# A change to a kernel

A Trainium2 kernel in raw Bass. Each change is traced through the code before it is run; then its result is given, and at the end why.

## The reference

~~~python
import numpy as np
import jax
import jax.numpy as jnp
def _softmax(x, axis=-1):
    return jax.nn.softmax(x, axis=axis)
def _gelu(x):
    return jax.nn.gelu(x, approximate=True)
def _silu(x):
    return jax.nn.silu(x)
def _sigmoid(x):
    return jax.nn.sigmoid(x)
def _layernorm(x, axis=-1, eps=1e-05):
    m = jnp.mean(x, axis=axis, keepdims=True)
    v = jnp.var(x, axis=axis, keepdims=True)
    return (x - m) / jnp.sqrt(v + eps)
def _scatter_add(tgt, idx, src, axis=0):
    return tgt.at[idx].add(src)
def _segment_sum(src, seg, n):
    return jax.ops.segment_sum(src, seg, n)
kernel_name = 'mk_adj_resnorm_d1_adj_r2_a5696c'
def setup_inputs(seed: int=0):
    np.random.seed(seed)
    _w = jnp.asarray
    def _rec_inputs():
        import jax
        import jax.numpy as jnp
        _gk = jax.random.key(seed)
        x = -0.0005207 + 1.001 * jax.random.normal(jax.random.fold_in(_gk, 1), (4096, 128), jnp.float32)
        _a = jax.random.bernoulli(jax.random.fold_in(_gk, 2), 0.000488281, (4096, 4096))
        _a = jnp.logical_or(_a, jnp.swapaxes(_a, -1, -2))
        _a = jnp.logical_or(_a, jnp.eye(4096, dtype=bool))
        _af = _a.astype(jnp.float32)
        _af = _af * jax.random.uniform(jax.random.fold_in(_gk, 3), (4096, 4096), jnp.float32, 0.05, 5.41998)
        adj = _af
        return (x, adj)
    x, adj = _rec_inputs()
    def _L0_gnn_setup():
        import jax, jax.numpy as jnp
        import numpy as np
        N = 4096
        C = 128
        key = jax.random.key(seed)
        k1, k2, k3 = jax.random.split(key, 3)
        x = jax.random.normal(k1, (N, C), dtype=jnp.float32)
        evals = jax.random.uniform(k2, (N,), dtype=jnp.float32)
        evecs = jax.random.normal(k3, (N, N), dtype=jnp.float32)
        t = jnp.ones((1,), dtype=jnp.float32)
        return {'x': x, 'evals': evals, 'evecs': evecs, 't': t}
    _L0_gnn_all = _L0_gnn_setup()
    _L0_gnn_in = {k: v for k, v in _L0_gnn_all.items() if k in ('evals', 't')}
    del _L0_gnn_all
    return {'x': x, 'adj': adj, 'L0_gnn_evals': _L0_gnn_in['evals'], 'L0_gnn_t': _L0_gnn_in['t']}
def reference(x, adj, L0_gnn_evals, L0_gnn_t):
    import jax
    import jax.numpy as jnp
    def _L0_gnn_ref(x, evals, evecs, t):
        import jax, jax.numpy as jnp
        import numpy as np
        N = 4096
        C = 128
        t_eff = jnp.clip(t[0], 1e-08, None)
        x_spec = jnp.einsum('nk,nc->kc', evecs, x)
        coefs = jnp.exp(-evals * t_eff)[:, None]
        out = jnp.einsum('nk,kc->nc', evecs, coefs * x_spec)
        return out
    x = _layernorm(x + _L0_gnn_ref(x, L0_gnn_evals, adj, L0_gnn_t), axis=-1)
    return x
_drawn_inputs = setup_inputs
def setup_inputs(seed=0):
    import zlib
    import numpy as np
    out = dict(_drawn_inputs(seed))
    spreads = {}
    factors = {}
    for name, (base, spread) in spreads.items():
        noise = np.random.default_rng([zlib.crc32(name.encode()), seed]).standard_normal(out[name].shape)
        drawn = base * np.exp(spread * noise) if base else spread * noise
        out[name] = jnp.asarray(drawn.astype(out[name].dtype))
    for name, factor in factors.items():
        out[name] = (out[name] * factor).astype(out[name].dtype)
    return out
~~~

## The kernel

This version passes the check below.

~~~python
from contextlib import ExitStack
import concourse.bass as bass
from concourse import mybir
F32 = mybir.dt.float32
F32R = mybir.dt.float32r
ALU = mybir.AluOpType
ACT = mybir.ActivationFunctionType
P = 128
Q = 32
W = 512
U = W // P
BUFFERS = 4
KEPT = 8
PASSING = 2
TURN = 16
EPS = 1e-5
T_MIN = 1e-8
def heat_layernorm(nc: bass.Bass, x: bass.AP, adj: bass.AP, evals: bass.AP, t: bass.AP, out: bass.AP):
    N, C = x.shape
    G = N // W
    B = N // W
    GROUPS = B * G
    TILES = GROUPS * U
    LAG = G + 1
    KT = N // P
    TURNS = (GROUPS - LAG) // TURN
    TT = TURN * U
    LEAD = LAG * U
    TAIL = TILES - LEAD
    assert C == P and N % W == 0 and TURN == 2 * G == 2 * KEPT and B % 2 == 0 and LAG % 2 == 1
    def rows(a, g):
        if g % 2 == 0:
            return a.rearrange("(g p u) c -> g p u c", p=P, u=U)[g]
        return a.rearrange("(g u p) c -> g p u c", p=P, u=U)[g]
    adj_by_quadrant = adj.rearrange("(g m r) k -> g r m k", r=Q, m=W // Q)
    with ExitStack() as ctx:
        def sb(name, shape, dt=F32):
            return ctx.enter_context(nc.sbuf_tensor(name, shape, dt))
        def sem(name):
            return ctx.enter_context(nc.semaphore(name))
        kept = sb("kept", [P, KEPT, U, W])
        passing = sb("passing", [P, PASSING, U, W])
        again = sb("again", [P, PASSING, W // Q, P])
        turned = sb("turned", [P, U, W])
        x_hi = sb("x_hi", [P, G, U, C], F32R)
        x_lo = sb("x_lo", [P, G, U, C], F32R)
        acc = sb("acc", [P, G, W])
        a_hi = sb("a_hi", [P, BUFFERS, W], F32R)
        a_lo = sb("a_lo", [P, BUFFERS, W], F32R)
        at_hi = sb("at_hi", [P, BUFFERS, W], F32R)
        at_lo = sb("at_lo", [P, BUFFERS, W], F32R)
        y_sb = sb("y_sb", [P, 2, W])
        s_hi = sb("s_hi", [P, 2, 2, U, C], F32R)
        s_lo = sb("s_lo", [P, 2, 2, U, C], F32R)
        ident = sb("ident", [P, P])
        evals_sb = sb("evals_sb", [KT, 2, P])
        t_sb = sb("t_sb", [KT, 1])
        neg_t = sb("neg_t", [KT, 1])
        coef_rows = sb("coef_rows", [KT, 2, P])
        coef = sb("coef", [P, 2, KT])
        eps_sb = sb("eps_sb", [P, 1])
        stats = sb("stats", [P, U, 6])
        mean_var = sb("mean_var", [P, 2, U, 2])
        std = sb("std", [P, 2, U])
        rstd = sb("rstd", [P, 2, U])
        shift = sb("shift", [P, 2, U])
        y_ps = ctx.enter_context(nc.psum_tensor("y_ps", [P, 2, W], F32))
        o_ps = ctx.enter_context(nc.psum_tensor("o_ps", [P, 2, W], F32))
        at_ps = ctx.enter_context(nc.psum_tensor("at_ps", [P, U, W], F32))
        x_loaded = [sem(f"x_loaded{g}") for g in range(G)]
        kept_loaded = [sem(f"kept_loaded{k}") for k in range(KEPT)]
        passing_loaded = [sem(f"passing_loaded{k}") for k in range(PASSING)]
        again_loaded = [sem(f"again_loaded{k}") for k in range(PASSING)]
        spectrum_loaded = sem("spectrum_loaded")
        out_stored = sem("out_stored")
        ident_zeroed = sem("ident_zeroed")
        ident_ready = sem("ident_ready")
        t_ready = sem("t_ready")
        eps_ready = sem("eps_ready")
        coef_rows_ready = sem("coef_rows_ready")
        coef_transposed = sem("coef_transposed")
        coef_ready = sem("coef_ready")
        x_hi_ready = sem("x_hi_ready")
        x_lo_ready = sem("x_lo_ready")
        x_transposed = sem("x_transposed")
        a_hi_ready = sem("a_hi_ready")
        a_lo_ready_dve = sem("a_lo_ready_dve")
        a_lo_ready_pool = sem("a_lo_ready_pool")
        first_done = sem("first_done")
        at_transposed = sem("at_transposed")
        at_turned = sem("at_turned")
        at_hi_ready = sem("at_hi_ready")
        at_lo_ready_dve = sem("at_lo_ready_dve")
        at_lo_ready_pool = sem("at_lo_ready_pool")
        second_done = sem("second_done")
        acc_written = sem("acc_written")
        y_copied = sem("y_copied")
        y_transposed = sem("y_transposed")
        s_scaled = sem("s_scaled")
        s_hi_ready = sem("s_hi_ready")
        s_ready = sem("s_ready")
        rows_transposed = sem("rows_transposed")
        stats_ready = sem("stats_ready")
        mean_var_ready = sem("mean_var_ready")
        std_ready = sem("std_ready")
        rstd_ready = sem("rstd_ready")
        shift_ready = sem("shift_ready")
        rows_ready = sem("rows_ready")
        def adj_tile(n):
            i = n // U
            return kept[:, i // 2 % KEPT, n % U] if i % 2 == 0 else passing[:, i // 2 % PASSING, n % U]
        def own(m):
            return m // U // 2 * U + m % U + 1
        def odd(m):
            return m // U % 2 == 1
        def on_pool(m):
            return m >= TAIL and odd(m)
        def pool_count(m):
            return sum(on_pool(k) for k in range(TAIL, m + 1))
        def at_tile(m):
            return turned[:, m % U] if on_pool(m) else at_ps[:, m % U]
        def finished(i):
            return i - LAG - 1 - (GROUPS - G)
        def s_made(i):
            return [(i // G - 1, i % G)] if i % G < 2 and G <= i <= GROUPS + 1 else []
        out_rows = [kept[:, 0:2].rearrange("p k u w -> p (k u) w")[:, g] for g in range(G)]
        block = ctx.enter_context(nc.Block())
        @block.sync
        def _(sp):
            def load_kept(i, turn=0):
                sp.dma_start(kept[:, i // 2 % KEPT], rows(adj, i % G)[:, :, bass.ts(turn * 2 + i // G, W)]
                             ).then_inc(kept_loaded[i // 2 % KEPT], 16)
            def load_passing(i, turn=0):
                sp.dma_start(passing[:, i // 2 % PASSING], rows(adj, i % G)[:, :, bass.ts(turn * 2 + i // G, W)]
                             ).then_inc(passing_loaded[i // 2 % PASSING], 16)
            def load_again(j, turn=0):
                for b in range(U):
                    columns = bass.ds(turn * (2 * W) + (j // G * W + b * P), P)
                    sp.dma_start(again[b * Q:(b + 1) * Q, j // 2 % PASSING], adj_by_quadrant[j % G, :, :, columns]
                                 ).then_inc(again_loaded[j // 2 % PASSING], 16)
            def step(i, turn=0):
                j = i - LAG
                if i % 2 == 1:
                    if 0 <= j and i + 7 < GROUPS:
                        sp.wait_ge(at_transposed, turn * (TT // 2) + own(j * U + U - 1))
                        load_kept(i + 7, turn)
                    if i + 4 < GROUPS:
                        sp.wait_ge(first_done, turn * TT + (i + 1) * U)
                        load_passing(i + 4, turn)
                elif 0 <= j and j + 4 < GROUPS:
                    sp.wait_ge(at_turned, turn * (TT // 2) + own(j * U + U - 1))
                    load_again(j + 4, turn)
            for i in range(LAG + 6):
                if i < G:
                    sp.dma_start(acc[:, i].rearrange("p (u c) -> p u c", u=U), rows(x, i)).then_inc(x_loaded[i], 16)
                if i % 2 == 0:
                    load_kept(i)
                elif i < 4:
                    load_passing(i)
                elif i <= LAG + 2:
                    step(i - 4)
                if i == LAG + 1:
                    load_again(1)
                if i == LAG + 3:
                    load_again(3)
            with sp.Fori(0, TURNS) as turn:
                for i in range(LAG, LAG + TURN):
                    step(i, turn)
            for i in range(LAG + TURNS * TURN, GROUPS + LAG):
                step(i)
            for g in range(G):
                sp.wait_ge(rows_ready, U * (g + 1))
                sp.dma_start(rows(out, g), out_rows[g].rearrange("p (u c) -> p u c", u=U)).then_inc(out_stored, 16)
            sp.wait_ge(out_stored, 16 * G)
        @block.gpsimd
        def _(pool):
            pool.memset(ident[:], 0.0).then_inc(ident_zeroed, 1)
            pool.wait_ge(ident_zeroed, 1)
            pool.affine_select(out=ident[:], in_=ident[:], compare_op=ALU.not_equal, fill=1.0, base=0,
                               pattern=[[-1, P]], channel_multiplier=1).then_inc(ident_ready, 1)
            def split_low(n, turn=0):
                pool.wait_ge(a_hi_ready, turn * TT + (n + 1))
                pool.tensor_tensor(a_lo[:, n % BUFFERS], adj_tile(n), a_hi[:, n % BUFFERS].bitcast(F32),
                                   ALU.subtract).then_inc(a_lo_ready_pool, 1)
            with pool.Fori(0, TURNS) as turn:
                for n in range(LEAD, LEAD + TT):
                    split_low(n, turn)
            for n in range(LEAD + TURNS * TT, TILES):
                split_low(n)
            for m in range(TAIL, TILES):
                if on_pool(m):
                    pool.wait_ge(at_hi_ready, m + 1)
                    pool.tensor_tensor(at_lo[:, m % BUFFERS], turned[:, m % U], at_hi[:, m % BUFFERS].bitcast(F32),
                                       ALU.subtract).then_inc(at_lo_ready_pool, 1)
        @block.scalar
        def _(act):
            def load_spectrum():
                act.dma_start(evals_sb[:, 0], evals.rearrange("(k p) -> k p", p=P)).then_inc(spectrum_loaded, 16)
                for b in range(B):
                    act.dma_start(evals_sb[b * U:(b + 1) * U, 1].rearrange("k (b c) -> k b c", c=Q),
                                  evals[b * W:(b + 1) * W].rearrange("(b k c) -> k b c", k=U, c=Q)
                                  ).then_inc(spectrum_loaded, 16)
                act.dma_start(t_sb[:], t.rearrange("(a b) -> a b", a=1).to_broadcast([KT, 1])).then_inc(spectrum_loaded, 16)
            def split_high(n, turn=0):
                i = n // U
                if n % U == 0 and i % 2 == 0:
                    act.wait_ge(kept_loaded[i // 2 % KEPT], turn * 16 + 16 * (i // 2 // KEPT + 1))
                if n % U == 0 and i % 2 == 1:
                    act.wait_ge(passing_loaded[i // 2 % PASSING],
                                turn * (16 * TURN // 2 // PASSING) + 16 * (i // 2 // PASSING + 1))
                if n >= BUFFERS:
                    act.wait_ge(first_done, turn * TT + (n + 1 - BUFFERS))
                act.activation(a_hi[:, n % BUFFERS], adj_tile(n), ACT.Copy).then_inc(a_hi_ready, 1)
            def split_high_transposed(m, turn=0):
                if odd(m):
                    act.wait_ge(at_turned, turn * (TT // 2) + own(m))
                    act.wait_ge(second_done, turn * TT + (m + 1 - BUFFERS))
                else:
                    act.wait_ge(at_transposed, turn * (TT // 2) + own(m))
                act.activation(at_hi[:, m % BUFFERS], at_tile(m), ACT.Copy).then_inc(at_hi_ready, 1)
            def copy_y(b, turn=0):
                act.wait_ge(first_done, turn * TT + G * U * (b + 1))
                if b >= 1:
                    act.wait_ge(s_ready, turn * 4 + 2 * b)
                act.activation(y_sb[:, 0], y_ps[:, b % 2], ACT.Copy).then_inc(y_copied, 1)
                act.activation(y_sb[:, 1].rearrange("p (k b c) -> p k b c", k=U, c=Q),
                               y_ps[:, b % 2].rearrange("p (b k c) -> p k b c", k=U, c=Q), ACT.Copy).then_inc(y_copied, 1)
            def split_s_high(b, order, turn=0):
                act.wait_ge(s_scaled, turn * 4 + (2 * b + order + 1))
                if b >= 2:
                    act.wait_ge(second_done, turn * TT + G * U * (b - 1))
                act.activation(s_hi[:, b % 2, order], y_sb[:, order].rearrange("p (u c) -> p u c", u=U), ACT.Copy).then_inc(s_hi_ready, 1)
            def deviation(g):
                act.wait_ge(mean_var_ready, g + 1)
                if g >= 2:
                    act.wait_ge(rstd_ready, g - 1)
                act.activation(std[:, g % 2], mean_var[:, g % 2, :, 1], ACT.Sqrt, bias=eps_sb[:]).then_inc(std_ready, 1)
            def normalise(g, u):
                act.wait_ge(shift_ready, g + 1)
                act.activation(out_rows[g][:, u * C:(u + 1) * C], y_ps[:, g % 2, u * C:(u + 1) * C], ACT.Identity,
                               scale=rstd[:, g % 2, u:u + 1], bias=shift[:, g % 2, u:u + 1]).then_inc(rows_ready, 1)
            def step(i, turn=0):
                j = i - LAG
                for u in range(U):
                    if i < GROUPS:
                        split_high(i * U + u, turn)
                    for b, order in s_made(i):
                        if order == 0 and u == 2:
                            copy_y(b, turn)
                    if j >= 0:
                        split_high_transposed(j * U + u, turn)
                    for b, order in s_made(i - 1):
                        if u == 1:
                            split_s_high(b, order, turn)
                    if u == 1 and finished(i) >= 1:
                        deviation(finished(i) - 1)
                    if u == 3 and finished(i) >= 1:
                        normalise(finished(i) - 1, 0)
                    if u < 3 and finished(i) >= 2:
                        normalise(finished(i) - 2, u + 1)
            for g in range(G):
                act.wait_ge(x_loaded[g], 16)
                act.activation(x_hi[:, g], acc[:, g].rearrange("p (u c) -> p u c", u=U), ACT.Copy).then_inc(x_hi_ready, 1)
                step(g)
                if g == 1:
                    load_spectrum()
                act.wait_ge(x_transposed, g + 1)
                act.wait_ge(x_lo_ready, g + 1)
                act.activation(acc[:, g], at_ps[:, g % U], ACT.Copy).then_inc(acc_written, 1)
            act.wait_ge(spectrum_loaded, 16 * (B + 2))
            act.wait_ge(t_ready, 1)
            act.activation(coef_rows[:], evals_sb[:], ACT.Exp, scale=neg_t[:]).then_inc(coef_rows_ready, 1)
            step(G)
            with act.Fori(0, TURNS) as turn:
                for i in range(LAG, LAG + TURN):
                    step(i, turn)
            act.wait_ge(eps_ready, 1)
            for i in range(LAG + TURNS * TURN, GROUPS + LAG):
                step(i)
            for u in range(1, U):
                normalise(G - 3, u)
            for g in (G - 2, G - 1):
                deviation(g)
                for u in range(U):
                    normalise(g, u)
        @block.vector
        def _(dve):
            dve.memset(eps_sb[:], EPS).then_inc(eps_ready, 1)
            def split_low(n):
                dve.wait_ge(a_hi_ready, n + 1)
                dve.tensor_tensor(a_lo[:, n % BUFFERS], adj_tile(n), a_hi[:, n % BUFFERS].bitcast(F32),
                                  ALU.subtract).then_inc(a_lo_ready_dve, 1)
            def turn_tile(m, turn=0):
                j = m // U
                if m % U == 0:
                    dve.wait_ge(again_loaded[j // 2 % PASSING],
                                turn * (16 * U * TURN // 2 // PASSING) + 16 * U * (j // 2 // PASSING + 1))
                if not on_pool(m):
                    dve.wait_ge(at_lo_ready_dve, turn * TT + (m - U + 1))
                k = m % U
                dve.transpose(at_tile(m).rearrange("p (m r) -> p m r", r=Q),
                              again[:, j // 2 % PASSING, :, k * Q:(k + 1) * Q]).then_inc(at_turned, 1)
            def split_low_transposed(m, turn=0):
                dve.wait_ge(at_hi_ready, turn * TT + (m + 1))
                dve.tensor_tensor(at_lo[:, m % BUFFERS], at_tile(m),
                                  at_hi[:, m % BUFFERS].bitcast(F32), ALU.subtract).then_inc(at_lo_ready_dve, 1)
            def accumulate(j, turn=0):
                dve.wait_ge(second_done, turn * TT + U * (j + 1))
                dve.tensor_tensor(acc[:, j % G], o_ps[:, j % 2], acc[:, j % G], ALU.add).then_inc(acc_written, 1)
            def scale_s(b, order, turn=0):
                dve.wait_ge(y_transposed, turn * 4 + (2 * b + order + 1))
                c = coef[:, order, bass.ds(turn * (2 * U) + b * U, U)].unsqueeze(2).to_broadcast([P, U, C])
                dve.tensor_tensor(y_sb[:, order].rearrange("p (u c) -> p u c", u=U),
                                  y_ps[:, b % 2].rearrange("p (u c) -> p u c", u=U), c, ALU.mult).then_inc(s_scaled, 1)
            def split_s_low(b, order, turn=0):
                dve.wait_ge(s_hi_ready, turn * 4 + (2 * b + order + 1))
                dve.tensor_tensor(s_lo[:, b % 2, order], y_sb[:, order].rearrange("p (u c) -> p u c", u=U),
                                  s_hi[:, b % 2, order].bitcast(F32), ALU.subtract).then_inc(s_ready, 1)
            def statistics(g):
                dve.wait_ge(rows_transposed, g + 1)
                for u in range(U):
                    dve.bn_stats(stats[:, u], y_ps[:, g % 2, u * C:(u + 1) * C]).then_inc(stats_ready, 1)
                dve.wait_ge(stats_ready, U * (g + 1))
                if g >= 2:
                    dve.wait_ge(std_ready, g - 1)
                for u in range(U):
                    last = dve.bn_aggr(mean_var[:, g % 2, u], stats[:, u])
                last.then_inc(mean_var_ready, 1)
            def shift_and_scale(g):
                dve.wait_ge(std_ready, g + 1)
                if g >= 2:
                    dve.wait_ge(rows_ready, U * (g - 1))
                dve.reciprocal(rstd[:, g % 2], std[:, g % 2]).then_inc(rstd_ready, 1)
                dve.wait_ge(rstd_ready, g + 1)
                dve.scalar_tensor_tensor(shift[:, g % 2], mean_var[:, g % 2, :, 0], -1.0, rstd[:, g % 2],
                                         ALU.mult, ALU.mult).then_inc(shift_ready, 1)
            def tile_step(i, u, turn=0):
                j = i - LAG
                m = j * U + u
                for b, order in s_made(i):
                    if u == 3:
                        scale_s(b, order, turn)
                for b, order in s_made(i - 1):
                    if u == 0:
                        split_s_low(b, order, turn)
                if u == 0 and finished(i) >= 1:
                    shift_and_scale(finished(i) - 1)
                if u == 3 and finished(i) >= 0:
                    statistics(finished(i))
                if j >= 0 and m + 2 < TILES and not on_pool(m + 2):
                    split_low_transposed(m + 2, turn)
                if j >= 0 and m + 4 < TILES and odd(m + 4):
                    turn_tile(m + 4, turn)
            def step(i, turn=0):
                for u in range(1, U):
                    tile_step(i, u, turn)
                tile_step(i + 1, 0, turn)
                if i >= LAG:
                    accumulate(i - LAG, turn)
            for g in range(G):
                dve.wait_ge(x_hi_ready, g + 1)
                dve.tensor_tensor(x_lo[:, g], acc[:, g].rearrange("p (u c) -> p u c", u=U),
                                  x_hi[:, g].bitcast(F32), ALU.subtract).then_inc(x_lo_ready, 1)
                for n in range(g * U, (g + 1) * U):
                    split_low(n)
            dve.wait_ge(spectrum_loaded, 16 * (B + 2))
            dve.tensor_scalar(neg_t[:], t_sb[:], T_MIN, -1.0, ALU.max, ALU.mult).then_inc(t_ready, 1)
            for n in range(G * U, LEAD):
                split_low(n)
            dve.wait_ge(coef_transposed, 1)
            dve.tensor_copy(coef[:].rearrange("p o k -> p (o k)"), o_ps[:, 0, 0:2 * KT]).then_inc(coef_ready, 1)
            dve.wait_ge(coef_ready, 1)
            for u in range(U):
                tile_step(G, u)
            split_low_transposed(0)
            split_low_transposed(1)
            tile_step(LAG, 0)
            with dve.Fori(0, TURNS) as turn:
                for i in range(LAG, LAG + TURN):
                    step(i, turn)
            for i in range(LAG + TURNS * TURN, GROUPS + LAG):
                step(i)
            statistics(G - 1)
            shift_and_scale(G - 1)
        @block.tensor
        def _(pe):
            pe.wait_ge(ident_ready, 1)
            def transpose_tiles(m):
                for u in range(U):
                    last = pe.transpose(at_ps[:, m % U, u * P:(u + 1) * P],
                                        kept[:, m // U // 2 % KEPT, u, m % U * P:(m % U + 1) * P], ident[:])
                last.then_inc(at_transposed, 1)
            def first_product(n, turn=0):
                i, y = n // U, y_ps[:, n // U // G % 2]
                g, u = i % G, n % U
                first, end = g == 0 and u == 0, g == G - 1 and u == U - 1
                hi, lo = a_hi[:, n % BUFFERS], a_lo[:, n % BUFFERS]
                pe.wait_ge(a_hi_ready, turn * TT + (n + 1))
                if first and i // G >= 2:
                    pe.wait_ge(s_scaled, turn * 4 + 2 * (i // G - 1))
                pe.matmul(y, x_hi[:, g, u], hi, start=first, stop=False)
                pe.matmul(y, x_lo[:, g, u], hi, start=False, stop=False)
                if n < LEAD:
                    pe.wait_ge(a_lo_ready_dve, n + 1)
                else:
                    pe.wait_ge(a_lo_ready_pool, turn * TT + (n + 1 - LEAD))
                pe.matmul(y, x_hi[:, g, u], lo, start=False, stop=end).then_inc(first_done, 1)
            def second_product(m, turn=0):
                j, k, o = m // U, m % U, o_ps[:, m // U % 2]
                s_h, s_l = s_hi[:, j // G % 2, j % 2, k], s_lo[:, j // G % 2, j % 2, k]
                hi, lo = at_hi[:, m % BUFFERS], at_lo[:, m % BUFFERS]
                if k == 0:
                    if j % G < 2:
                        pe.wait_ge(s_ready, turn * 4 + (2 * (j // G) + j % G + 1))
                    pe.wait_ge(acc_written, turn * TURN + (G + j - 1))
                pe.wait_ge(at_hi_ready, turn * TT + (m + 1))
                pe.matmul(o, s_h, hi, start=k == 0, stop=False)
                pe.matmul(o, s_l, hi, start=False, stop=False)
                if on_pool(m):
                    pe.wait_ge(at_lo_ready_pool, pool_count(m))
                elif m >= TAIL:
                    pe.wait_ge(at_lo_ready_dve, m + 1 - pool_count(m))
                else:
                    pe.wait_ge(at_lo_ready_dve, turn * TT + (m + 1))
                pe.matmul(o, s_h, lo, start=False, stop=k == U - 1).then_inc(second_done, 1)
            def transpose_y(b, order, turn=0):
                pe.wait_ge(y_copied, turn * 4 + 2 * (b + 1))
                if order == 1:
                    pe.wait_ge(s_scaled, turn * 4 + (2 * b + 1))
                for k in range(U):
                    last = pe.transpose(y_ps[:, b % 2, k * C:(k + 1) * C], y_sb[:, order, k * P:(k + 1) * P], ident[:])
                last.then_inc(y_transposed, 1)
            def transpose_rows(g):
                pe.wait_ge(acc_written, GROUPS + g + 1)
                if g >= 2:
                    pe.wait_ge(rows_ready, U * (g - 1))
                for u in range(U):
                    last = pe.transpose(y_ps[:, g % 2, u * C:(u + 1) * C], acc[:, g, u * P:(u + 1) * P], ident[:])
                last.then_inc(rows_transposed, 1)
            def step(i, turn=0):
                j = i - LAG
                for u in range(U):
                    m = j * U + u
                    if j >= 0 and m + 3 < TILES and not odd(m + 3):
                        transpose_tiles(m + 3)
                    if i < GROUPS:
                        first_product(i * U + u, turn)
                    for b, order in s_made(i):
                        if u == 1:
                            transpose_y(b, order, turn)
                    if j >= 0:
                        second_product(m, turn)
                    if u == 1 and finished(i) >= 0:
                        transpose_rows(finished(i))
            for g in range(G):
                pe.wait_ge(x_loaded[g], 16)
                if g >= U:
                    pe.wait_ge(acc_written, g - U + 1)
                for u in range(U):
                    last = pe.transpose(at_ps[:, g % U, u * P:(u + 1) * P], acc[:, g, u * C:(u + 1) * C], ident[:])
                last.then_inc(x_transposed, 1)
                pe.wait_ge(x_lo_ready, g + 1)
                step(g)
            pe.wait_ge(coef_rows_ready, 1)
            for order in range(2):
                last = pe.transpose(o_ps[:, 0, order * KT:(order + 1) * KT], coef_rows[:, order],
                                    ident[0:KT, 0:KT])
            last.then_inc(coef_transposed, 1)
            step(G)
            pe.wait_ge(acc_written, G)
            for m in range(3):
                transpose_tiles(m)
            with pe.Fori(0, TURNS) as turn:
                for i in range(LAG, LAG + TURN):
                    step(i, turn)
            for i in range(LAG + TURNS * TURN, GROUPS + LAG):
                step(i)
            transpose_rows(G - 1)
def kernel(x, adj, L0_gnn_evals, L0_gnn_t):
    import numpy as np
    from concourse import bacc
    from concourse.bass_utils import run_bass_kernel_spmd
    nc = bacc.Bacc("TRN2", target_bir_lowering=False, num_devices=1)
    given = {"x": x, "adj": adj, "evals": L0_gnn_evals, "t": L0_gnn_t}
    arrays = {name: np.ascontiguousarray(a) for name, a in given.items()}
    ins = [nc.dram_tensor(name, a.shape, mybir.dt.from_np(a.dtype), kind="ExternalInput").ap()
           for name, a in arrays.items()]
    out = nc.dram_tensor("out", arrays["x"].shape, F32, kind="ExternalOutput").ap()
    heat_layernorm(nc, *ins, out)
    return run_bass_kernel_spmd(nc, [arrays], core_ids=[0]).results[0]["out"]
~~~

## The check

Each version is built for the chip and then run in the instruction-level simulator with its race detector on. The run must end, and the outputs must be finite and agree with the reference within bounds. A version can fail by a data race, a semaphore race, a deadlock, NaN or inf, wrong values, a read of memory that it has not written, or a refusal by the build. The simulator fills memory that was never written with NaN and refuses most reads of bytes that still belong to an earlier tile.

## Change 1, to the kernel above

~~~diff
--- before.py
+++ after.py
@@ -114,7 +114,7 @@
         def odd(m):
             return m // U % 2 == 1
         def on_pool(m):
-            return m >= TAIL and odd(m)
+            return m >= TAIL and odd(m) and False
         def pool_count(m):
             return sum(on_pool(k) for k in range(TAIL, m + 1))
         def at_tile(m):
~~~

### Trace

1. The diff has one hunk. `on_pool(m)` becomes `m >= TAIL and odd(m) and False`, so it is false for every m. Touched through its callers: `pool_count`, `at_tile`, the Pool tail loop, `turn_tile`, `tile_step`, `split_high_transposed`, `split_low_transposed`, `second_product`; buffers `turned`, the four `at_ps` banks and `at_lo`; semaphores `at_lo_ready_pool` and `at_lo_ready_dve`.

2. Constants: G = 8, GROUPS = 64, TILES = 256, LAG = 9, LEAD = 36, TAIL = 220, TURNS = 3, TT = 64. The Fori runs cover j = 0..47. The static steps i = 57..72 cover j = 48..63, m = 192..255. The affected odd tiles are 220..223, 228..231, and so on to 252..255.

3. Does any wait on Pool remain without its increment? `pool.tensor_tensor(at_lo...)` is no longer emitted. In `second_product`, `if on_pool(m)` is never taken and `pool_count(m)` is an empty count, 0, so m >= TAIL waits `at_lo_ready_dve` >= m+1. DVE now emits `split_low_transposed(m + 2)` for every tile: 0 and 1 before the loop, then 2..255. The count after tile m is m+1; at m = 255 it is 256. `a_lo_ready_pool` still has its own increments. Closed.

4. Does anyone read `turned` unwritten? `at_tile(m)` now gives `at_ps[:, m % U]` to writer (`dve.transpose`), ACT reader and DVE reader alike. `turned` is allocated and unused. The transpose's output is 4-byte float, a width the Trainium skill permits VectorE to write to PSUM.

5. Is an `at_ps` bank overwritten too early? Tile 228 goes to bank 0, last holding tile 224. `turn_tile(228)` waits `at_lo_ready_dve` >= 225, so the low split of 224 is complete; that split waited `at_hi_ready` >= 225, so ACT's read is complete too. Next, `transpose_tiles(232)` on PE at m = 229 follows `second_product(228)`, which waited `at_lo_ready_dve` >= 229, covering both reads of 228. Each bank thus has one engine's access at a time, which answers the skill's PSUM collision warning.

6. Are `at_hi` and `at_lo` slots safe? For odd m, `act.wait_ge(second_done, ... m + 1 - BUFFERS)`: tile 228 waits 225, so product 224 has finished. DVE's low split of 228 waits `at_hi_ready` >= 229 and inherits this. Even tile 232 waits `at_transposed`; its PE transpose comes after `second_product(228)`, and the skill states that matmuls complete in program order. Closed.

7. Can the extra DVE waits make a cycle with the finishing stage? At i = 66, `statistics(0)` precedes the split of 233; it needs PE past product 229, whose low split was issued at m = 227. `transpose_rows(0)` needs `acc_written` 65, given by `accumulate(56)` at the end of DVE step 65. No cycle.

8. The tighter trip is i = 67 to 68, j = 59. DVE at m = 235 splits 237, needing ACT at i = 68, u = 1; that needs `second_done` 234, product 233, whose split was issued at m = 231. `shift_and_scale(1)` then waits `std_ready` 2; `deviation(1)` follows that same `at_hi` write. Split 238 needs `at_turned` for 238, issued at m = 234, and `second_done` 235. PE at m = 237 waits in `transpose_rows(2)` for `rows_ready` 4; `normalise(0, 3)` comes at ACT i = 68, u = 2, after `at_hi` 238, requiring nothing PE has yet to do. Split 240 needs `transpose_tiles(240)`, issued before product 237. Every wait points backwards.

9. Last trip, j = 63: splits 254 and 255 are issued at m = 252 and 253; `turn_tile(255)` at m = 251 waits 252. `tile_step(73, 0)` has m = 256, so both guards `m + 2 < TILES` and `m + 4 < TILES` stop it, and only `shift_and_scale(6)` remains. `statistics(7)` follows `accumulate(63)`, which gives `acc_written` 72, the value `transpose_rows(7)` waits for.

10. Do loads or outputs lose ordering? `load_again` still waits `at_turned` and `load_kept` `at_transposed`; both counts are unchanged. `out_rows` reuses kept slots 0 and 1, last holding groups 48 and 50, read long before `normalise` starts at i = 67, with the Pool split ordered through `a_lo_ready_pool` and `first_done`.

11. The tail's subtraction moves from Pool to DVE with the same operands and arithmetic, so values stand. The riskiest new access is the DVE transpose into `at_ps` in the tail, closed by `dve.wait_ge(at_lo_ready_dve, turn * TT + (m - U + 1))`. No fault was found; the forecast is a pass, with slower tail work on DVE.

Verdict before the run: it passes the check (chance of passing: 95 in 100).

### Result

The version passed the check.

## Why change 1 passed

A near version deadlocked:

~~~text
DeadlockException: Deadlock detected!
simulate(): machine quiescent with 23 timeline(s) still parked — deadlock:
  core 0 I-1688: parked on SemWait { wait: SyncWait { sync_type: semaphore, id: 137, ant_name: Some("at_turned"), wait_mode: sem_ge_imm, wait_value: Some(116), wait_reg: None }, receive_overhead_ns: 4 }
  core 0 I-2509: parked on SemWait { wait: SyncWait { sync_type: semaphore, id: 139, ant_name: Some("at_lo_ready_dve"), wait_mode: sem_ge_imm, wait_value: Some(228), wait_reg: None }, receive_overhead_ns: 7 }
[cut]
~~~

From that version to this one:

~~~diff
--- before.py
+++ after.py
@@ -115,5 +115,5 @@
             return m // U % 2 == 1
         def on_pool(m):
-            return m >= TAIL and odd(m) and m % 2 == 0
+            return m >= TAIL and odd(m) and False
         def pool_count(m):
             return sum(on_pool(k) for k in range(TAIL, m + 1))
~~~

It could most easily have broken at the unadjusted count in `turn_tile`: `dve.wait_ge(at_lo_ready_dve, turn * TT + (m - U + 1))`. That count is right only if DVE increments once for every tile. With `on_pool` false everywhere, `split_low_transposed(m + 2, turn)` runs for every tile. When DVE turns tile 231, at m = 227, splits 0 to 229 are issued: 230 increments, against a wait for 228.

The near version's `m % 2 == 0` sent tiles 220, 222, 228 and so on to Pool but left 221, 223, 229 and 231 on DVE. At the same point DVE had issued 230 - 3 = 227 increments and waited for 228 before the split that would supply another. Turn 229 had just passed, 226 against 226.

The message shows `at_lo_ready_dve` 228, this DVE wait, and `at_turned` 116, which is `own(231)`: both ACT, and SP before `load_again(61)`, wait there for the turn that never came. PE's own wait for 228, at tile 231, comes after an `at_hi_ready` wait that ACT cannot meet.

The kernel before the change sent every tail tile of an odd group to Pool, so `if not on_pool(m)` skipped the wait there. The rule, from the code: when an engine waits on a semaphore that only it increments, the count must not exceed the increments issued ahead of the wait, and must still cover the tile it guards. A chip run: not run.

The trace in hindsight. The forecast was right. Steps 3 and 5 decided it: DVE's count reaches m+1 for every tile, so the wait of 225 for tile 228 is met and guards its bank. Step 8 has one slip: "i = 67 to 68, j = 59"; i = 67 gives j = 58, and m = 235 lies there; only i = 68 is j = 59. Its waits recount correctly. The pass settles the doubts over cycles and over the `at_ps` reuse in the simulator only.

To carry over. When a predicate moves some tiles' work to another engine, recount every wait on the per-engine semaphore, including those guarded by the same predicate that use a plain tile index, at every tile from the first where the split is partial.
